# A change to a kernel

A Trainium2 kernel in raw Bass. Each change is traced through the code before it is run; then its result is given, and at the end why.

## The inputs

From the reference program:

~~~python
kernel_name = 'mk_seq_preln_d1_jaxref_r8_be47e3'
~~~

The reference program's inputs, by name, type and shape:

~~~text
L0_attn_x: float32 [2, 1024, 128]
L0_attn_Wq: float32 [128, 128]
L0_attn_bq: float32 [128]
L0_attn_Wk: float32 [128, 128]
L0_attn_bk: float32 [128]
L0_attn_Wv: float32 [128, 128]
L0_attn_bv: float32 [128]
L0_attn_Wo: float32 [128, 128]
L0_attn_bo: float32 [128]
L0_ffn_Wq: float32 [128, 128]
L0_ffn_bq: float32 [128]
L0_ffn_Wk: float32 [128, 128]
L0_ffn_bk: float32 [128]
L0_ffn_Wv: float32 [128, 128]
L0_ffn_bv: float32 [128]
L0_ffn_Wp: float32 [128, 128]
L0_ffn_bp: float32 [128]
L0_ffn_Wr: float32 [15, 128]
L0_ffn_br: float32 [15]
L0_ffn_Ws: float32 [2, 128]
L0_ffn_bs: float32 [2]
L0_ffn_temperature: float32 [16, 1, 1]
L0_ffn_query_embedding: float32 [16, 1, 8]
~~~

## The kernel

This version passes the check below. Parts that the changes do not touch are left out, as marked.

~~~python
import concourse.bass as bass
from concourse import mybir
from contextlib import ExitStack
F32 = mybir.dt.float32
BF16 = mybir.dt.bfloat16
ALU = mybir.AluOpType
ACT = mybir.ActivationFunctionType
AX = mybir.AxisListType
B, S, D, H = 2, 1024, 128, 16
DH = D // H
TILES = S // 128
HALF = 512
PAIRS = H // 2
SEGMENTS = 2 * B
ALL_PAIRS = SEGMENTS * PAIRS
NG = H - 1
TOP = 3
EPS = 1e-5
COMBOS = 6
CROWS = COMBOS * DH
MROWS = 3 * DH
MAIN_PARTS = {"q": (0, 0, 1), "k": (1, 0, 0)}
VROW = DH + 1
VPAIR = 2 * TILES * VROW
AHEAD = 4
FIRST_STEPS = (2, 1, 2, 1, 2, 1, 2, 1)
W_COLS = {}
_at = 0
for _name, _n in (("q1", D), ("k1", D), ("v1", D), ("o1", D), ("q2", D), ("k2", D), ("v2", D),
                  ("p2", D + NG + 2), ("ident", D), ("same_head", D)):
    W_COLS[_name] = (_at, _at + _n)
    _at += _n
W_WIDTH = _at
COLS = ["bq1", "bk1", "bq2", "bk2", "qe", "temp"]
R_COLS = {}
# ... lines 36 to 38 left out
    _at += _n
R_WIDTH = _at
OUTW = D + NG + 2
EXTRA = {}
def _plan():
    def put(at, kind, g, n):
        EXTRA[at] = (kind, g, n)
    for at, kind, n in (((1, 0), "t", 0), ((1, 1), "t", 1), ((1, 2), "q", 0), ((1, 3), "q", 1),
                        ((1, 6), "k", 0), ((1, 7), "k", 1), ((2, 0), "v", 0), ((2, 1), "v", 1)):
        put(at, kind, 1, n)
    for b in range(B):
        p = PAIRS * (b + 1) + 1
        for s, kind, n in ((1, "y", 0), (2, "y", 1), (8, "t", 0), (9, "t", 1), (10, "q", 0), (11, "q", 1),
                           (14, "n", 0), (15, "n", 1), (16, "k", 0), (17, "k", 1), (18, "v", 0), (19, "v", 1)):
            put((p + s // TILES, s % TILES), kind, b if kind == "y" else B + b, n)
    for n in range(3):
        put((ALL_PAIRS - 1, n + 1), "z", 0, n)
_plan()
SUMS_STEP, SUMS_AT = 6, [PAIRS, 2 * PAIRS, ALL_PAIRS - 2]
TURN_STEP = 5
def later(p, s, steps):
    return (p + (s + steps) // TILES, (s + steps) % TILES)
def extra_at(p, s):
    return [EXTRA[p, s]] if isinstance(p, int) and (p, s) in EXTRA else []
def extras_before(p, s=0):
    return sum(at < (p, s) for at in EXTRA)
# ... lines 65 to 67 left out
def moe_attention_program(nc, x, wmat, wcol, wrow, out, qc, kc, os_, rs_):
    ctx = ExitStack()
    with ctx:
        def sb(name, shape, dt=F32):
            return ctx.enter_context(nc.sbuf_tensor(name, shape, dt))
        def sem(name):
            return ctx.enter_context(nc.semaphore(name))
        X = sb("X", [128, B, TILES, D])
        W = sb("W", [128, W_WIDTH])
        C = sb("C", [128, len(COLS)])
        R = sb("R", [128, R_WIDTH])
# ... lines 79 to 84 left out
        stats = sb("stats", [128, TILES, 6])
        mv = sb("mv", [128, TILES, 2])
        var = sb("var", [128, TILES])
        half_neg = sb("half_neg", [128, TILES])
        rstd = sb("rstd", [128, TILES])
        neg_mean = sb("neg_mean", [128, TILES])
        shift = sb("shift", [128, TILES])
        XN = sb("XN", [128, TILES, D])
        XNT = sb("XNT", [128, S])
        QT = sb("QT", [128, S])
        QR = sb("QR", [128, S])
        KR = sb("KR", [128, S])
        QB = sb("QB", [128, 3, S], BF16)
        KB = sb("KB", [128, 3, S], BF16)
        SQ = sb("SQ", [128, S])
        N2 = sb("N2", [128, S])
        LN2 = sb("LN2", [128, S])
        Y = sb("Y", [128, S])
        VA = sb("VA", [128, ALL_PAIRS, VPAIR])
        STQ = sb("STQ", [128, 2, 2, S], BF16)
        STK = sb("STK", [128, 2, S], BF16)
        MXQ = sb("MXQ", [128, 2, 2, S], BF16)
        MXK = sb("MXK", [128, 2, S], BF16)
        VR = sb("VR", [128, 2, VPAIR])
        NM = sb("NM", [128, 2, 2 * TILES])
        NB = sb("NB", [2 * TILES, 2, 2, 128], BF16)
        PT = sb("PT", [128, 2, 4, HALF])
        E = sb("E", [128, 2, HALF])
        ON = sb("ON", [128, S])
        DEN = sb("DEN", [128, S])
        DC = sb("DC", [128, 128])
        RC = sb("RC", [128, 128])
        RDEN = sb("RDEN", [128, S])
        ONN = sb("ONN", [128, S])
        Z = sb("Z", [128, TILES, OUTW])
        GL = sb("GL", [128, TILES, NG + 2])
        GE = sb("GE", [128, TILES, NG + 2])
        GM = sb("GM", [128, 2, TILES])
        T8 = sb("T8", [128, TILES, 8])
        GS = sb("GS", [128, 2, TILES])
        GR = sb("GR", [128, 2, TILES])
        G3 = sb("G3", [128, 3, TILES])
        SW = sb("SW", [128, TILES, 2])
        gate = sb("gate", [128, TILES])
        ST = ctx.enter_context(nc.psum_tensor("ST", [128, 2, HALF], F32))
        MX = ctx.enter_context(nc.psum_tensor("MX", [128, 2, 2 * HALF], F32))
        PV = ctx.enter_context(nc.psum_tensor("PV", [128, HALF], F32))
        XB = ctx.enter_context(nc.psum_tensor("XB", [128, HALF], F32))
        last_bank = [ST[:, 0, :], ST[:, 1, :], XB[:, :]]
        first_bank = {("t", 0): ST[:, 0, :], ("t", 1): ST[:, 1, :], ("q", 0): MX[:, 0, 0:HALF],
                      ("q", 1): MX[:, 0, HALF:], ("k", 0): MX[:, 1, 0:HALF], ("k", 1): MX[:, 1, HALF:],
                      ("v", 0): XB[:, :], ("v", 1): PV[:, :]}
        FIRST = [("t", 0), ("t", 1), ("q", 0), ("k", 0), ("q", 1), ("k", 1), ("v", 0), ("v", 1)]
# ... lines 138 to 145 left out
        small_ready = sem("small_ready")
# ... lines 147 to 149 left out
        st_ready, exp_done = sem("st_ready"), sem("exp_done")
        mx_ready, mx_taken = sem("mx_ready"), sem("mx_taken")
        nm_first, nm_ready = sem("nm_first"), sem("nm_ready")
        pv_done, evac = sem("pv_done"), sem("evac")
        e_store = [sem(f"e_store{u}") for u in range(2)]
        first_full = sem("first_full")
        xb_full = sem("xb_full")
        stats_dve, var_ready, ln_pool = sem("stats_dve"), sem("var_ready"), sem("ln_pool")
        xn_first, xn_ready = sem("xn_first"), sem("xn_ready")
        xnt_ready = sem("xnt_ready")
        q_first, q_rest, q_second = sem("q_first"), sem("q_rest"), sem("q_second")
        k_first, k_rest, k_second = sem("k_first"), sem("k_rest"), sem("k_second")
        v_ready, sq_act, n_act = sem("v_ready"), sem("sq_act"), sem("n_act")
        q_third, k_third, q_pool = sem("q_third"), sem("k_third"), sem("q_pool")
        first_main, first_rest = sem("first_main"), sem("first_rest")
        main_stored, rest_stored = sem("main_stored"), sem("rest_stored")
        on_loaded, dc_loaded, dc_ready, rc_stored, r_loaded = (sem("on_loaded"), sem("dc_loaded"),
                                                               sem("dc_ready"), sem("rc_stored"), sem("r_loaded"))
        on_ready, last_dve = sem("on_ready"), sem("last_dve")
        biased, y_taken = sem("biased"), sem("y_taken")
        z_ready, z_taken = sem("z_ready"), sem("z_taken")
        g_dve, g_act, out_ready, out_stored = sem("g_dve"), sem("g_act"), sem("out_ready"), sem("out_stored")
        ITERATIONS = ALL_PAIRS // 2
        SPANS = [(0, 1), (1, 2), (2, 4), (4, 5), (5, 6), (6, 8), (8, 9), (9, 10), (10, 15), (15, 16)]
        def xb_use(p, s):
            return p + 1 + extras_before(p, s) + (s >= TURN_STEP)
        G_STEPS, G_BEFORE = 18, 5
        block = ctx.enter_context(nc.Block())
        def wait(eng, s, value):
            if not isinstance(value, int) or value > 0:
                eng.wait_ge(s, value)
        def store_main(eng, g, q=True):
            for c, part in enumerate(MAIN_PARTS["q" if q else "k"]):
                eng.dma_start((qc if q else kc)[c, D * g:D * (g + 1), :], QB[:, part, :] if q else KB[:, 2 - part, :])\
                   .then_inc(main_stored if g else first_main, 16)
        def store_rest(eng, g, q=True):
            scratch, B3 = (qc, QB) if q else (kc, KB)
            eng.dma_start(scratch[3:6, D * g:D * (g + 1), :].rearrange("c p t -> p c t"), B3[:, :, :])\
               .then_inc(rest_stored if g else first_rest, 16)
        MAIN, REST = 6 * 16, 2 * 16
        @block.sync
        def _(sp):
# ... lines 192 to 216 left out
            def store_result(p, u):
                for hh in range(2):
                    for qh in range(2):
                        g = 2 * hh + qh
                        sp.dma_start(os_[bass.ds(2 * p + hh, 1), qh], E[32 * g:32 * g + VROW, u, :])\
                          .then_inc(e_store[u], 16)
            def pair(p, u, first=False, left=3):
                if left >= 1:
                    if not first:
                        sp.wait_ge(pv_done, TILES * p)
                    load_scores(p + 1, 1 - u)
                if not first:
                    sp.wait_ge(evac, p)
                    store_result(p - 1, 1 - u)
                if left >= 3:
                    sp.wait_ge(mx_ready, 2 * TILES * (p + 2))
                    load_max(p + 3, 1 - u)
                if left >= 1:
                    sp.wait_ge(nm_ready, p + 2)
                    load_shift(1 - u)
# ... lines 237 to 274 left out
                with sp.Fori(4 * g + 2, 4 * g + 6) as k:
                    pair(2 * k + 1, 1)
                    pair(2 * k + 2, 0)
            for left in (2, 1, 0):
                p = ALL_PAIRS - 1 - left
                pair(p, p % 2, left=left)
            sp.wait_ge(evac, ALL_PAIRS)
            store_result(ALL_PAIRS - 1, 1)
            for b in range(B):
                sp.wait_ge(out_ready, b + 1)
                sp.dma_start(out[b * S:(b + 1) * S].rearrange("(t p) c -> p t c", p=128), X[:, b])\
                  .then_inc(out_stored, 16)
            sp.wait_ge(out_stored, 16 * B)
            sp.wait_ge(rc_stored, 16 * 3)
            for u in range(2):
                sp.wait_ge(e_store[u], ALL_PAIRS // 2 * 64)
        @block.tensor
        def _(pe):
            def maxima(pm, u, qt, it):
                if qt == 0 and isinstance(pm, int) and pm == 0:
                    pe.wait_ge(ld_first, 12 * 16)
                elif qt == 0:
                    pe.wait_ge(ld_mx[u], 64 * (it + u))
                for hh in range(2):
                    wait(pe, mx_taken, 2 * TILES * pm + 2 * qt + hh - 1)
                    for kh in range(2):
                        here = slice(kh * HALF, (kh + 1) * HALF)
                        last = nc.tensor.matmul(MX[:, hh, here], MXQ[:, u, hh, qt * 128:(qt + 1) * 128],
                                                MXK[:, u, here], start=True, stop=True)
                    last.then_inc(mx_ready, 1)
            bank_use = [None]
            def wait_bank(turned):
                if bank_use[0] is None:
                    wait(pe, nm_ready, turned)
                    return
                kind, g, n = bank_use[0]
                if kind == "q" and g >= B:
                    pe.wait_ge(sq_act, 2 * (g - B) + n + 1)
                elif kind == "n":
                    pe.wait_ge(n_act, 4 * (g - B) + n + 1)
                else:
                    reader = {"t": xnt_ready, "q": q_rest, "k": k_rest, "v": v_ready, "y": y_taken, "z": z_taken}
                    pe.wait_ge(reader[kind], 2 * g + n + 1)
                bank_use[0] = None
            def turn_maxima(pm, u):
                pe.wait_ge(mx_taken, 2 * TILES * pm + 2 * TILES)
                wait_bank(pm)
                nc.tensor.transpose(XB[0:2 * TILES, 0:128], NM[:, u, :], w["ident"]).then_inc(xb_full, 1)
# ... lines 323 to 330 left out
            def values(p, u, s):
                pe.wait_ge(exp_done, 4 * TILES * p + 4 * s + 4)
                if s == 0:
                    wait(pe, evac, p)
                for j in range(4):
                    half, hh = j // 2, j % 2
                    g = 2 * hh + half
                    v = (hh * TILES + s) * VROW
                    last = nc.tensor.matmul(PV[32 * g:32 * g + VROW, :], VR[:, u, v:v + VROW],
                                            PT[:, s % 2, j, :], start=(s == 0), stop=(s == TILES - 1))
                last.then_inc(pv_done, 1)
            def pair(p, u, it, first=False, left=2):
                pe.wait_ge(ld_st[u], 80 * it + 80)
                pe.wait_ge(ld_m[u], 64 * it + 64)
                for s in range(TILES):
                    if s == TURN_STEP and left >= 1:
                        turn_maxima(p + 1, 1 - u)
                    scores(p, u, s, 0)
                    for i, (ahead, qt) in enumerate(due(s, first)):
                        if i == 1:
                            scores(p, u, s, 1)
                        if ahead <= left:
                            maxima(p + ahead, (u + ahead) % 2, qt, it + (u + ahead) // 2)
                    if len(due(s, first)) == 1:
                        scores(p, u, s, 1)
                    if s > 0:
                        values(p, u, s - 1)
                    elif not first:
                        values(p - 1, 1 - u, TILES - 1)
                    for kind, g, n in extra_at(p, s):
                        wait_bank(min(p + 1 + (s >= TURN_STEP), ALL_PAIRS))
                        tile(kind, g, n, XB[:, :]).then_inc(xb_full, 1)
                        bank_use[0] = (kind, g, n)
            def body(it, first=False, last=False):
                pair(2 * it, 0, it, first, left=1 if last else 2)
                pair(2 * it + 1, 1, it, left=0 if last else 2)
            def tile(kind, g, n, to):
# ... lines 368 to 375 left out
                        last = nc.tensor.transpose(to[:, t * 128:(t + 1) * 128], XN[:, 4 * n + t, :], w["ident"])
# ... lines 377 to 383 left out
                        last = nc.tensor.matmul(to[:, t * 128:(t + 1) * 128], XNT[:, k * 128:(k + 1) * 128],
                                                w[f"v{layer}"], start=True, stop=True)
                elif kind == "n":
                    pe.wait_ge(sq_act, 2 * (g - B) + n + 1)
                    last = nc.tensor.matmul(to, w["same_head"], SQ[:, here], start=True, stop=True)
                elif kind == "y":
                    pe.wait_ge(on_ready, g + 1)
                    for t in range(4):
                        k = 4 * n + t
                        last = nc.tensor.matmul(to[:, t * 128:(t + 1) * 128], ONN[:, k * 128:(k + 1) * 128],
                                                w["o1"], start=True, stop=True)
                else:
                    pe.wait_ge(on_ready, B + g + 1)
                    for t in range(3 * n, min(3 * n + 3, TILES)):
                        last = nc.tensor.matmul(to[:, t % 3 * OUTW:(t % 3 + 1) * OUTW],
                                                ONN[:, t * 128:(t + 1) * 128], w["p2"], start=True, stop=True)
                return last
            pe.wait_ge(w_loaded, 48)
            pe.wait_ge(scaled, 2)
            for kind, n in FIRST:
                tile(kind, 0, n, first_bank[kind, n]).then_inc(first_full, 1)
# ... lines 405 to 412 left out
                    wait_bank(2 * lo + 1)
                    with pe.Fori(lo, hi) as it:
                        body(it)
            values(ALL_PAIRS - 1, 1, TILES - 1)
            pe.wait_ge(exp_done, 4 * TILES * ALL_PAIRS)
            for n in range(3):
                tile("z", 1, n, last_bank[n]).then_inc(z_ready, 1)
        @block.scalar
        def _(act):
            def pair(p, u, it, first=False):
                for s in range(TILES):
                    step = TILES * p + s
                    for j in range(4):
                        n = 4 * step + j
                        act.wait_ge(st_ready, n + 1)
                        if j == 0:
                            wait(act, pv_done, step - 1)
                        nc.scalar.activation(PT[:, s % 2, j, :], ST[:, j % 2, :], ACT.Exp).then_inc(exp_done, 1)
                        if s == 1 and j == 1 and not first:
                            copy_out(p, 1 - u, 64 * (it - 1 + u))
                    for name, g, n in act_extras.pop((p, s), []) if isinstance(p, int) else []:
                        act_extra(name, g, n, p, s)
# ... lines 435 to 438 left out
            def body(it, first=False):
                pair(2 * it, 0, it, first)
                pair(2 * it + 1, 1, it)
            def act_extra(name, g, n, p, s, full=None):
# ... lines 443 to 469 left out
                elif name == "q second":
                    act.wait_ge(q_rest, 2 * g + n + 1)
                    nc.scalar.copy(QB[:, 1, here], QR[:, here]).then_inc(q_second, 1)
                elif name == "k second":
                    act.wait_ge(k_rest, 2 * g + n + 1)
                    nc.scalar.copy(KB[:, 1, here], KR[:, here]).then_inc(k_second, 1)
                elif name == "n":
                    nc.scalar.copy(N2[:, here], src).then_inc(n_act, 1)
                elif name == "rsqrt":
                    r = g - B
                    act.wait_ge(n_act, 4 * r + 2)
                    nc.scalar.activation(LN2[:, :], N2[:, :], ACT.Ln).then_inc(n_act, 1)
                    act.wait_ge(n_act, 4 * r + 3)
                    nc.scalar.activation(Y[:, :], LN2[:, :], ACT.Exp, scale=-0.5).then_inc(n_act, 1)
                elif name == "gates":
                    gates(g)
            def gates(b):
                act.wait_ge(g_dve, G_STEPS * b + G_BEFORE)
                nc.scalar.activation(GE[:, :, :], GL[:, :, :], ACT.Exp).then_inc(g_act, 1)
            act.wait_ge(x_loaded[0], 16)
            act.wait_ge(ln_pool, 2)
# ... lines 491 to 506 left out
            for (p, s), (kind, g, n) in sorted(EXTRA.items()):
                after = later(p, s, 1)
                if kind in ("t", "q", "k", "n"):
                    act_extras.setdefault((p, s), []).append((kind, g, n))
                if kind == "k" or (kind == "q" and g < B):
                    act_extras.setdefault(after, []).append((kind + " second", g, n))
                if kind == "n" and n == 1:
                    act_extras.setdefault(after, []).append(("rsqrt", g, n))
                if kind == "z" and n == 2:
                    act_extras.setdefault(after, []).append(("gates", g, n))
            for lo, hi in SPANS:
# ... lines 518 to 526 left out
        def _(dve):
            def maximum(pm, u, qt):
                for hh in range(2):
                    dve.wait_ge(mx_ready, 2 * TILES * pm + 2 * qt + hh + 1)
                    c = hh * TILES + qt
                    nc.vector.tensor_reduce(NM[:, u, c:c + 1], MX[:, hh, :], AX.X, ALU.max, negate=True)\
                      .then_inc(mx_taken, 1)
            def split_maxima(pm, u, stored, use):
                dve.wait_ge(xb_full, use + 1)
                wait(dve, ld_m[u], stored)
                nc.vector.tensor_copy(NB[:, u, 0, :], XB[0:2 * TILES, 0:128]).then_inc(nm_first, 1)
                dve.wait_ge(nm_first, pm + 1)
                nc.vector.tensor_tensor(NB[:, u, 1, :], XB[0:2 * TILES, 0:128], NB[:, u, 0, :], ALU.subtract)\
                  .then_inc(nm_ready, 1)
            def pair(p, u, it, extras, left=2, first=False):
                for s in range(TILES):
                    if s == TURN_STEP and left >= 1:
                        split_maxima(p + 1, 1 - u, 64 * (it + u), p + 1 + extras)
                    for ahead, qt in due(s, first):
                        if ahead <= left:
                            maximum(p + ahead, (u + ahead) % 2, qt)
                    for kind, g, n in norm_steps.get((p, s), []) if isinstance(p, int) else []:
                        if kind == "stats":
                            token_stats(g, g - B, n)
                        else:
                            norm(g)
                    if s == SUMS_STEP and isinstance(p, int) and p in SUMS_AT:
                        reciprocals(SUMS_AT.index(p))
                    for kind, g, n in extra_at(p, s):
                        use = xb_use(p, s)
                        extras += 1
                        if kind in ("q", "k", "v", "y", "z"):
                            dve_extra(kind, g, n, XB[:, :], use)
                        if kind == "z" and n == 2:
                            gates(0)
            def body(it, extras, first=False, last=False):
                pair(2 * it, 0, it, extras, left=1 if last else 2, first=first)
                if isinstance(it, int):
                    extras = extras_before(2 * it + 1)
                pair(2 * it + 1, 1, it, extras, left=0 if last else 2)
            def dve_extra(kind, g, n, src, use=None, full=None):
                layer = 1 if g < B else 2
                here = slice(n * HALF, (n + 1) * HALF)
                if kind in ("q", "k"):
                    if kind == "q" and layer == 2:
                        return
                    dve.wait_ge(q_first if kind == "q" else k_first, 2 * g + n + 1)
                    rest, part = (QR, QB[:, 0, here]) if kind == "q" else (KR, KB[:, 2, here])
                    bias = qbias[:, :] if kind == "q" else col[f"bk{layer}"]
                    nc.vector.scalar_tensor_tensor(rest[:, here], src, bias, part, ALU.add, ALU.subtract)\
                      .then_inc(q_rest if kind == "q" else k_rest, 1)
                    return
                if full is None:
                    dve.wait_ge(xb_full, use + 1)
                else:
                    dve.wait_ge(first_full, full + 1)
                if kind == "v":
                    for t in range(4):
                        where = VA[:, PAIRS * g:PAIRS * (g + 1), :]\
                            .rearrange("p j (e k d) -> p j e k d", e=2, k=TILES)[:, :, :, 4 * n + t, 0:DH]\
                            .rearrange("p j e d -> p (j e) d")
                        last = nc.vector.tensor_tensor(
                            where, src[:, t * 128:(t + 1) * 128].rearrange("p (h d) -> p h d", d=DH),
                            row[f"bv{layer}"].rearrange("p (h d) -> p h d", d=DH), ALU.add)
                    last.then_inc(v_ready, 1)
                elif kind == "y":
                    dve.wait_ge(biased, g + 1)
                    Xh = X[:, g, 4 * n:4 * n + 4, :].rearrange("p t c -> p (t c)")
                    nc.vector.tensor_tensor(Xh, src, Xh, ALU.add).then_inc(y_taken, 1)
                elif kind == "z":
                    take_z(n, src)
            def take_z(n, src):
                m = min(3, TILES - 3 * n)
                return nc.vector.tensor_copy(Z[:, 3 * n:3 * n + m, :],
                                             src[:, 0:m * OUTW].rearrange("p (t c) -> p t c", t=m))\
                         .then_inc(z_taken, 1)
# ... lines 603 to 620 left out
            def gates(b):
                steps = [0]
                def then(ins):
                    steps[0] += 1
                    ins.then_inc(g_dve, 1)
                    dve.wait_ge(g_dve, G_STEPS * b + steps[0])
                if b == 1:
                    for n in range(3):
                        dve.wait_ge(z_ready, n + 1)
                        take_z(n, last_bank[n])
                dve.wait_ge(z_taken, 3 * b + 3)
                then(nc.vector.tensor_tensor(GL[:, :, :], Z[:, :, D:OUTW],
                                             row["brs"].unsqueeze(1).to_broadcast([128, TILES, NG + 2]), ALU.add))
                part = [slice(0, NG), slice(NG, NG + 2)]
                for i in range(2):
                    then(nc.vector.tensor_reduce(GM[:, i, :], GL[:, :, part[i]], AX.X, ALU.max))
                for i in range(2):
                    n = part[i].stop - part[i].start
                    then(nc.vector.tensor_tensor(GL[:, :, part[i]], GL[:, :, part[i]],
                                                 GM[:, i, :].unsqueeze(2).to_broadcast([128, TILES, n]),
                                                 ALU.subtract))
                assert steps[0] == G_BEFORE
                dve.wait_ge(g_act, b + 1)
                for t in range(TILES):
                    last = nc.vector.max(T8[:, t, :], GE[:, t, 0:NG])
                then(last)
                for i in range(2):
                    then(nc.vector.tensor_reduce(GS[:, i, :], GE[:, :, part[i]], AX.X, ALU.add))
                then(nc.vector.reciprocal(GR[:, :, :], GS[:, :, :]))
                then(nc.vector.tensor_reduce(G3[:, 0, :], T8[:, :, 0:TOP], AX.X, ALU.add))
                then(nc.vector.tensor_tensor(G3[:, 0, :], G3[:, 0, :], GR[:, 0, :], ALU.mult))
                then(nc.vector.tensor_tensor(SW[:, :, :], GE[:, :, part[1]],
                                             GR[:, 1, :].unsqueeze(2).to_broadcast([128, TILES, 2]), ALU.mult))
                then(nc.vector.tensor_tensor(G3[:, 1, :], SW[:, :, 0], SW[:, :, 1], ALU.add))
                then(nc.vector.tensor_tensor(G3[:, 1, :], G3[:, 1, :], SW[:, :, 0], ALU.mult))
                then(nc.vector.tensor_tensor(G3[:, 2, :], G3[:, 0, :], SW[:, :, 1], ALU.mult))
                then(nc.vector.tensor_scalar(G3[:, 1, :], G3[:, 1, :], 2.0, None, ALU.mult))
                then(nc.vector.tensor_scalar(G3[:, 2, :], G3[:, 2, :], 2.0 * TOP, None, ALU.mult))
                then(nc.vector.tensor_tensor(gate[:, :], G3[:, 1, :], G3[:, 2, :], ALU.add))
                dve.wait_ge(biased, B + b + 1)
                for t in range(TILES):
                    last = nc.vector.scalar_tensor_tensor(X[:, b, t, :], Z[:, t, 0:D], gate[:, t:t + 1],
                                                          X[:, b, t, :], ALU.mult, ALU.add)
                last.then_inc(out_ready, 1)
                assert steps[0] == G_STEPS, steps[0]
# ... lines 666 to 679 left out
            for full, (kind, n) in enumerate(FIRST):
                if kind in ("q", "k"):
                    dve_extra(kind, 0, n, first_bank[kind, n], full=full)
            dve.wait_ge(ones_ready, 1)
            for full, (kind, n) in enumerate(FIRST):
                if kind == "v":
                    dve_extra(kind, 0, n, first_bank[kind, n], full=full)
            nc.vector.memset(STQ[:].bitcast(F32), 0.0).then_inc(fill_ready, 1)
            for qt in range(TILES):
                maximum(0, 0, qt)
            split_maxima(0, 0, 0, 0)
            nc.vector.memset(PV[:, :], 0.0).then_inc(pv_zero, 1)
            dve.wait_ge(small_act, 2)
            nc.vector.scalar_tensor_tensor(head_scale[:, :], col["temp"], 0.0, soft[:, 2:3], ALU.max, ALU.add)\
              .then_inc(small_ready, 1)
# ... lines 695 to 711 left out
                else:
                    with dve.Fori(lo, hi) as it:
                        body(it, extras)
            dve.wait_ge(on_loaded, 3 * 32 + 64)
            nc.vector.reciprocal(RDEN[:, :], DEN[:, :]).then_inc(last_dve, 1)
            dve.wait_ge(last_dve, 1)
            nc.vector.tensor_tensor(ONN[:, :], ON[:, :], RDEN[:, :], ALU.mult).then_inc(on_ready, 1)
            gates(1)
        @block.gpsimd
        def _(pool):
            nc.gpsimd.memset(VA[:, :, :], 1.0).then_inc(ones_ready, 1)
            def norm(g, b):
                pool.wait_ge(var_ready, 2 * g + 1)
                if g == 1:
                    pool.wait_ge(xn_first, TILES)
                elif g > 1:
                    pool.wait_ge(xn_ready, g - 1)
                nc.gpsimd.tensor_tensor(rstd[:, :], var[:, :], half_neg[:, :], ALU.pow).then_inc(ln_pool, 1)
                pool.wait_ge(ln_pool, 2 * g + 1)
                pool.wait_ge(var_ready, 2 * g + 2)
                nc.gpsimd.tensor_tensor(shift[:, :], neg_mean[:, :], rstd[:, :], ALU.mult).then_inc(ln_pool, 1)
                if g == 0:
                    return
# ... lines 735 to 746 left out
            def store(g, q):
                store_main(pool, g, q)
                store_rest(pool, g, q)
            def queries2(g):
                k = [9 * (g - B)]
                def then(ins):
                    k[0] += 1
                    ins.then_inc(q_pool, 1)
                    pool.wait_ge(q_pool, k[0])
                pool.wait_ge(n_act, 4 * (g - B) + 4)
                then(nc.gpsimd.tensor_tensor(LN2[:, :], Y[:, :], Y[:, :], ALU.mult))
                then(nc.gpsimd.tensor_tensor(LN2[:, :], LN2[:, :], N2[:, :], ALU.mult))
                then(nc.gpsimd.tensor_scalar(LN2[:, :], LN2[:, :], -0.5, 1.5, ALU.mult, ALU.add))
                then(nc.gpsimd.tensor_tensor(Y[:, :], Y[:, :], LN2[:, :], ALU.mult))
                then(nc.gpsimd.tensor_tensor(QT[:, :], QT[:, :], Y[:, :], ALU.mult))
                then(nc.gpsimd.tensor_scalar(QT[:, :], QT[:, :], col["qe"], head_scale[:, :], ALU.add, ALU.mult))
                then(nc.gpsimd.tensor_scalar(QB[:, 0, :], QT[:, :], 1.0, 1.0, ALU.mult, ALU.mult))
                then(nc.gpsimd.tensor_tensor(QR[:, :], QT[:, :], QB[:, 0, :], ALU.subtract))
                then(nc.gpsimd.tensor_scalar(QB[:, 1, :], QR[:, :], 1.0, 1.0, ALU.mult, ALU.mult))
                nc.gpsimd.tensor_tensor(QB[:, 2, :], QR[:, :], QB[:, 1, :], ALU.subtract).then_inc(q_third, 1)
                pool.wait_ge(q_third, g + 1)
# ... lines 768 to 774 left out
            def reload(e):
                for u in range(2):
                    pool.wait_ge(e_store[u], 256 * e + 256)
                wait(pool, on_ready, e)
                for qh in range(2):
                    here = slice(qh * HALF, (qh + 1) * HALF)
                    src = os_[H * e:H * (e + 1), qh]
                    pool.dma_start(ON[:, here], src[:, 0:DH, :]).then_inc(on_loaded, 16)
                    if e == SEGMENTS - 1:
                        pool.dma_start(DEN[:, here], src[:, DH:VROW, :].to_broadcast([H, DH, HALF]))\
                            .then_inc(on_loaded, 16)
            def divide(e):
                heads = slice(H * e, H * (e + 1))
                pool.dma_start(DC[:, :], os_[heads, :, DH, :].rearrange("h a (k n) -> (h a) k n", n=128))\
                    .then_inc(dc_loaded, 16)
                pool.wait_ge(dc_ready, e + 1)
                pool.dma_start(rs_[heads].rearrange("h (k n) -> (h k) n", n=128), RC[:, :]).then_inc(rc_stored, 16)
                pool.wait_ge(rc_stored, 16 * e + 16)
                pool.dma_start(RDEN[:, :], rs_[heads].unsqueeze(1).to_broadcast([H, DH, S])).then_inc(r_loaded, 16)
                pool.wait_ge(r_loaded, 16 * e + 16)
                pool.wait_ge(on_loaded, 32 * e + 32)
                nc.gpsimd.tensor_tensor(ONN[:, :], ON[:, :], RDEN[:, :], ALU.mult).then_inc(on_ready, 1)
# ... lines 797 to 816 left out
                store(B + b, False)
            reload(2)
            divide(2)
            reload(3)
_INS = ["x", "wmat", "wcol", "wrow"]
def kernel(**inputs):
    import numpy as np
# ... lines 824 to 827 left out
    L2 = {n: a["L0_ffn_" + n] for n in ("Wq", "bq", "Wk", "bk", "Wv", "bv", "Wp", "bp", "Wr", "br", "Ws", "bs",
                                         "temperature", "query_embedding")}
    f = np.float32
    eye = np.eye(D, dtype=f)
    heads = np.kron(np.eye(H, dtype=f), np.ones((DH, DH), f))
    arrays = {
        "x": np.ascontiguousarray(L1["x"].reshape(B * S, D)),
        "wmat": np.ascontiguousarray(np.concatenate(
            [L1["Wq"].T, L1["Wk"].T, L1["Wv"].T, L1["Wo"].T, L2["Wq"].T, L2["Wk"].T, L2["Wv"].T,
             L2["Wp"].T, L2["Wr"].T, L2["Ws"].T, eye, heads], axis=1)),
        "wcol": np.ascontiguousarray(np.stack(
            [L1["bq"], L1["bk"], L2["bq"], L2["bk"], L2["query_embedding"].reshape(D),
             np.repeat(L2["temperature"].reshape(H), DH)], axis=1)),
# ... lines 841 to 844 left out
    args = [nc.dram_tensor(n, arrays[n].shape, F32, kind="ExternalInput").ap() for n in _INS]
    args.append(nc.dram_tensor("out", (B * S, D), F32, kind="ExternalOutput").ap())
    args.append(nc.dram_tensor("q_parts", (COMBOS, SEGMENTS * D, S), BF16).ap())
    args.append(nc.dram_tensor("k_parts", (COMBOS, SEGMENTS * D, S), BF16).ap())
    args.append(nc.dram_tensor("head_sums", (SEGMENTS * H, 2, VROW, HALF), F32).ap())
    args.append(nc.dram_tensor("reciprocals", (SEGMENTS * H, S), F32).ap())
# ... lines 851 to 854 left out
~~~

## The check

Each version is built for the chip and then run in the instruction-level simulator with its race detector on. The run must end, and the outputs must be finite and agree with the reference within bounds. A version can fail by a data race, a semaphore race, a deadlock, NaN or inf, wrong values, a read of memory that it has not written, or a refusal by the build. The simulator fills memory that was never written with NaN and refuses most reads of bytes that still belong to an earlier tile.

## Change 1, to the kernel above

~~~diff
--- before.py
+++ after.py
@@ -27,7 +27,7 @@
 W_COLS = {}
 _at = 0
 for _name, _n in (("q1", D), ("k1", D), ("v1", D), ("o1", D), ("q2", D), ("k2", D), ("v2", D),
-                  ("p2", D + NG + 2), ("ident", D), ("same_head", D)):
+                  ("p2", D + NG + 2), ("ident", D), ("heads", H), ("sums", 4)):
     W_COLS[_name] = (_at, _at + _n)
     _at += _n
 W_WIDTH = _at
@@ -39,6 +39,7 @@
     _at += _n
 R_WIDTH = _at
 OUTW = D + NG + 2
+LAST = D - 2 * DH
 EXTRA = {}
 def _plan():
     def put(at, kind, g, n):
@@ -48,8 +49,9 @@
         put(at, kind, 1, n)
     for b in range(B):
         p = PAIRS * (b + 1) + 1
-        for s, kind, n in ((1, "y", 0), (2, "y", 1), (8, "t", 0), (9, "t", 1), (10, "q", 0), (11, "q", 1),
-                           (14, "n", 0), (15, "n", 1), (16, "k", 0), (17, "k", 1), (18, "v", 0), (19, "v", 1)):
+        for s, kind, n in ((2, "y", 0), (3, "y", 1), (9, "t", 0), (10, "t", 1), (11, "q", 0), (12, "q", 1),
+                           (14, "n", 0), (15, "k", 0), (16, "k", 1), (18, "v", 0), (19, "v", 1),
+                           (22, "r", 0), (23, "r", 1)):
             put((p + s // TILES, s % TILES), kind, b if kind == "y" else B + b, n)
     for n in range(3):
         put((ALL_PAIRS - 1, n + 1), "z", 0, n)
@@ -85,7 +87,7 @@
         stats = sb("stats", [128, TILES, 6])
         mv = sb("mv", [128, TILES, 2])
         var = sb("var", [128, TILES])
-        half_neg = sb("half_neg", [128, TILES])
+        half_neg = sb("half_neg", [128, TILES * H])
         rstd = sb("rstd", [128, TILES])
         neg_mean = sb("neg_mean", [128, TILES])
         shift = sb("shift", [128, TILES])
@@ -97,9 +99,9 @@
         QB = sb("QB", [128, 3, S], BF16)
         KB = sb("KB", [128, 3, S], BF16)
         SQ = sb("SQ", [128, S])
-        N2 = sb("N2", [128, S])
-        LN2 = sb("LN2", [128, S])
-        Y = sb("Y", [128, S])
+        N2 = sb("N2", [128, TILES * H])
+        RN = sb("RN", [128, TILES * H])
+        RH = sb("RH", [128, S])
         VA = sb("VA", [128, ALL_PAIRS, VPAIR])
         STQ = sb("STQ", [128, 2, 2, S], BF16)
         STK = sb("STK", [128, 2, S], BF16)
@@ -115,6 +117,8 @@
         DC = sb("DC", [128, 128])
         RC = sb("RC", [128, 128])
         RDEN = sb("RDEN", [128, S])
+        WL = sb("WL", [128, 2, 2 * OUTW])
+        RS = sb("RS", [128, TILES, 2])
         ONN = sb("ONN", [128, S])
         Z = sb("Z", [128, TILES, OUTW])
         GL = sb("GL", [128, TILES, NG + 2])
@@ -130,7 +134,8 @@
         MX = ctx.enter_context(nc.psum_tensor("MX", [128, 2, 2 * HALF], F32))
         PV = ctx.enter_context(nc.psum_tensor("PV", [128, HALF], F32))
         XB = ctx.enter_context(nc.psum_tensor("XB", [128, HALF], F32))
-        last_bank = [ST[:, 0, :], ST[:, 1, :], XB[:, :]]
+        last_bank = [XB[:, :], MX[:, 0, 0:HALF], MX[:, 0, HALF:]]
+        pair_bank = [ST[:, 0, :], ST[:, 1, :], MX[:, 1, 0:HALF], MX[:, 1, HALF:], PV[:, :], *last_bank]
         first_bank = {("t", 0): ST[:, 0, :], ("t", 1): ST[:, 1, :], ("q", 0): MX[:, 0, 0:HALF],
                       ("q", 1): MX[:, 0, HALF:], ("k", 0): MX[:, 1, 0:HALF], ("k", 1): MX[:, 1, HALF:],
                       ("v", 0): XB[:, :], ("v", 1): PV[:, :]}
@@ -160,12 +165,17 @@
         q_first, q_rest, q_second = sem("q_first"), sem("q_rest"), sem("q_second")
         k_first, k_rest, k_second = sem("k_first"), sem("k_rest"), sem("k_second")
         v_ready, sq_act, n_act = sem("v_ready"), sem("sq_act"), sem("n_act")
+        rn_ready, q_normed = sem("rn_ready"), sem("q_normed")
         q_third, k_third, q_pool = sem("q_third"), sem("k_third"), sem("q_pool")
         first_main, first_rest = sem("first_main"), sem("first_rest")
         main_stored, rest_stored = sem("main_stored"), sem("rest_stored")
         on_loaded, dc_loaded, dc_ready, rc_stored, r_loaded = (sem("on_loaded"), sem("dc_loaded"),
                                                                sem("dc_ready"), sem("rc_stored"), sem("r_loaded"))
-        on_ready, last_dve = sem("on_ready"), sem("last_dve")
+        on_ready = sem("on_ready")
+        wl_zero, wl_loaded = sem("wl_zero"), sem("wl_loaded")
+        last_loaded = [sem(f"last_loaded{half}") for half in range(2)]
+        last_inverse, last_ready = sem("last_inverse"), sem("last_ready")
+        pair_ready, rs_ready, pair_added = sem("pair_ready"), sem("rs_ready"), sem("pair_added")
         biased, y_taken = sem("biased"), sem("y_taken")
         z_ready, z_taken = sem("z_ready"), sem("z_taken")
         g_dve, g_act, out_ready, out_stored = sem("g_dve"), sem("g_act"), sem("out_ready"), sem("out_stored")
@@ -275,19 +285,30 @@
                 with sp.Fori(4 * g + 2, 4 * g + 6) as k:
                     pair(2 * k + 1, 1)
                     pair(2 * k + 2, 0)
+            sp.wait_ge(wl_zero, 1)
+            for hh in range(2):
+                for half in range(2):
+                    at, head = 32 * (2 * hh + half), DH * (H - 2 + hh)
+                    sp.dma_start(WL[at:at + DH, half, hh * OUTW:(hh + 1) * OUTW],
+                                 wmat[head:head + DH, W_COLS["p2"][0]:W_COLS["p2"][1]]).then_inc(wl_loaded, 16)
             for left in (2, 1, 0):
                 p = ALL_PAIRS - 1 - left
                 pair(p, p % 2, left=left)
-            sp.wait_ge(evac, ALL_PAIRS)
-            store_result(ALL_PAIRS - 1, 1)
+            sp.wait_ge(on_ready, SEGMENTS - 1)
+            for u in range(2):
+                sp.wait_ge(e_store[u], 64 * (ALL_PAIRS // 2 - u))
+            heads = slice(H * (SEGMENTS - 1), H * SEGMENTS - 2)
+            for qh in range(2):
+                here = slice(qh * HALF, (qh + 1) * HALF)
+                sp.dma_start(DEN[0:LAST, here], os_[heads, qh, DH:VROW, :].to_broadcast([H - 2, DH, HALF]))\
+                  .then_inc(last_loaded[qh], 16)
+                sp.dma_start(ON[0:LAST, here], os_[heads, qh, 0:DH, :]).then_inc(last_loaded[qh], 16)
             for b in range(B):
                 sp.wait_ge(out_ready, b + 1)
                 sp.dma_start(out[b * S:(b + 1) * S].rearrange("(t p) c -> p t c", p=128), X[:, b])\
                   .then_inc(out_stored, 16)
             sp.wait_ge(out_stored, 16 * B)
             sp.wait_ge(rc_stored, 16 * 3)
-            for u in range(2):
-                sp.wait_ge(e_store[u], ALL_PAIRS // 2 * 64)
         @block.tensor
         def _(pe):
             def maxima(pm, u, qt, it):
@@ -311,7 +332,9 @@
                 if kind == "q" and g >= B:
                     pe.wait_ge(sq_act, 2 * (g - B) + n + 1)
                 elif kind == "n":
-                    pe.wait_ge(n_act, 4 * (g - B) + n + 1)
+                    pe.wait_ge(n_act, g - B + 1)
+                elif kind == "r":
+                    pe.wait_ge(q_normed, 2 * (g - B) + n + 1)
                 else:
                     reader = {"t": xnt_ready, "q": q_rest, "k": k_rest, "v": v_ready, "y": y_taken, "z": z_taken}
                     pe.wait_ge(reader[kind], 2 * g + n + 1)
@@ -384,8 +407,16 @@
                         last = nc.tensor.matmul(to[:, t * 128:(t + 1) * 128], XNT[:, k * 128:(k + 1) * 128],
                                                 w[f"v{layer}"], start=True, stop=True)
                 elif kind == "n":
-                    pe.wait_ge(sq_act, 2 * (g - B) + n + 1)
-                    last = nc.tensor.matmul(to, w["same_head"], SQ[:, here], start=True, stop=True)
+                    pe.wait_ge(sq_act, 2 * (g - B) + 2)
+                    for t in range(TILES):
+                        last = nc.tensor.matmul(to[:, t * H:(t + 1) * H], SQ[:, t * 128:(t + 1) * 128], w["heads"],
+                                                start=True, stop=True)
+                elif kind == "r":
+                    pe.wait_ge(rn_ready, g - B + 1)
+                    for t in range(4):
+                        k = 4 * n + t
+                        last = nc.tensor.matmul(to[:, t * 128:(t + 1) * 128], RH[:, k * D:(k + 1) * D], w["ident"],
+                                                start=True, stop=True)
                 elif kind == "y":
                     pe.wait_ge(on_ready, g + 1)
                     for t in range(4):
@@ -393,10 +424,15 @@
                         last = nc.tensor.matmul(to[:, t * 128:(t + 1) * 128], ONN[:, k * 128:(k + 1) * 128],
                                                 w["o1"], start=True, stop=True)
                 else:
-                    pe.wait_ge(on_ready, B + g + 1)
+                    rows = D if g == 0 else LAST
+                    if g == 0:
+                        pe.wait_ge(on_ready, B + 1)
                     for t in range(3 * n, min(3 * n + 3, TILES)):
+                        if g == 1:
+                            pe.wait_ge(last_ready, 1 + t // 4)
                         last = nc.tensor.matmul(to[:, t % 3 * OUTW:(t % 3 + 1) * OUTW],
-                                                ONN[:, t * 128:(t + 1) * 128], w["p2"], start=True, stop=True)
+                                                ONN[0:rows, t * 128:(t + 1) * 128], w["p2"][0:rows],
+                                                start=True, stop=True)
                 return last
             pe.wait_ge(w_loaded, 48)
             pe.wait_ge(scaled, 2)
@@ -413,10 +449,23 @@
                     wait_bank(2 * lo + 1)
                     with pe.Fori(lo, hi) as it:
                         body(it)
-            values(ALL_PAIRS - 1, 1, TILES - 1)
-            pe.wait_ge(exp_done, 4 * TILES * ALL_PAIRS)
+            wait_bank(ALL_PAIRS)
             for n in range(3):
                 tile("z", 1, n, last_bank[n]).then_inc(z_ready, 1)
+            values(ALL_PAIRS - 1, 1, TILES - 1)
+            pe.wait_ge(wl_loaded, 64)
+            pe.wait_ge(evac, ALL_PAIRS)
+            for t in range(TILES):
+                nc.tensor.matmul(PV[:, 2 * t:2 * t + 2], E[:, 1, t % 4 * 128:(t % 4 + 1) * 128],
+                                 w["sums"][:, t // 4 * 2:t // 4 * 2 + 2], start=True, stop=True)\
+                  .then_inc(pair_ready, 1)
+            for t in range(TILES):
+                if t == 4:
+                    pe.wait_ge(rs_ready, 1)
+                if t >= 5:
+                    pe.wait_ge(z_taken, 3 + t - 4)
+                nc.tensor.matmul(pair_bank[t][:, 0:2 * OUTW], E[:, 1, t % 4 * 128:(t % 4 + 1) * 128],
+                                 WL[:, t // 4, :], start=True, stop=True).then_inc(pair_ready, 1)
         @block.scalar
         def _(act):
             def pair(p, u, it, first=False):
@@ -474,13 +523,8 @@
                     act.wait_ge(k_rest, 2 * g + n + 1)
                     nc.scalar.copy(KB[:, 1, here], KR[:, here]).then_inc(k_second, 1)
                 elif name == "n":
-                    nc.scalar.copy(N2[:, here], src).then_inc(n_act, 1)
-                elif name == "rsqrt":
-                    r = g - B
-                    act.wait_ge(n_act, 4 * r + 2)
-                    nc.scalar.activation(LN2[:, :], N2[:, :], ACT.Ln).then_inc(n_act, 1)
-                    act.wait_ge(n_act, 4 * r + 3)
-                    nc.scalar.activation(Y[:, :], LN2[:, :], ACT.Exp, scale=-0.5).then_inc(n_act, 1)
+                    wait(act, rn_ready, g - B)
+                    nc.scalar.copy(N2[:, :], src[:, 0:TILES * H]).then_inc(n_act, 1)
                 elif name == "gates":
                     gates(g)
             def gates(b):
@@ -510,8 +554,6 @@
                     act_extras.setdefault((p, s), []).append((kind, g, n))
                 if kind == "k" or (kind == "q" and g < B):
                     act_extras.setdefault(after, []).append((kind + " second", g, n))
-                if kind == "n" and n == 1:
-                    act_extras.setdefault(after, []).append(("rsqrt", g, n))
                 if kind == "z" and n == 2:
                     act_extras.setdefault(after, []).append(("gates", g, n))
             for lo, hi in SPANS:
@@ -555,7 +597,7 @@
                     for kind, g, n in extra_at(p, s):
                         use = xb_use(p, s)
                         extras += 1
-                        if kind in ("q", "k", "v", "y", "z"):
+                        if kind in ("q", "k", "v", "y", "z", "r"):
                             dve_extra(kind, g, n, XB[:, :], use)
                         if kind == "z" and n == 2:
                             gates(0)
@@ -593,6 +635,8 @@
                     dve.wait_ge(biased, g + 1)
                     Xh = X[:, g, 4 * n:4 * n + 4, :].rearrange("p t c -> p (t c)")
                     nc.vector.tensor_tensor(Xh, src, Xh, ALU.add).then_inc(y_taken, 1)
+                elif kind == "r":
+                    nc.vector.tensor_tensor(QT[:, here], src, QT[:, here], ALU.mult).then_inc(q_normed, 1)
                 elif kind == "z":
                     take_z(n, src)
             def take_z(n, src):
@@ -624,11 +668,10 @@
                     steps[0] += 1
                     ins.then_inc(g_dve, 1)
                     dve.wait_ge(g_dve, G_STEPS * b + steps[0])
-                if b == 1:
-                    for n in range(3):
-                        dve.wait_ge(z_ready, n + 1)
-                        take_z(n, last_bank[n])
-                dve.wait_ge(z_taken, 3 * b + 3)
+                if b == 0:
+                    dve.wait_ge(z_taken, 3)
+                else:
+                    dve.wait_ge(pair_added, 2 * TILES)
                 then(nc.vector.tensor_tensor(GL[:, :, :], Z[:, :, D:OUTW],
                                              row["brs"].unsqueeze(1).to_broadcast([128, TILES, NG + 2]), ALU.add))
                 part = [slice(0, NG), slice(NG, NG + 2)]
@@ -685,6 +728,7 @@
                 if kind == "v":
                     dve_extra(kind, 0, n, first_bank[kind, n], full=full)
             nc.vector.memset(STQ[:].bitcast(F32), 0.0).then_inc(fill_ready, 1)
+            nc.vector.memset(WL[:, :, :], 0.0).then_inc(wl_zero, 1)
             for qt in range(TILES):
                 maximum(0, 0, qt)
             split_maxima(0, 0, 0, 0)
@@ -712,10 +756,32 @@
                 else:
                     with dve.Fori(lo, hi) as it:
                         body(it, extras)
-            dve.wait_ge(on_loaded, 3 * 32 + 64)
-            nc.vector.reciprocal(RDEN[:, :], DEN[:, :]).then_inc(last_dve, 1)
-            dve.wait_ge(last_dve, 1)
-            nc.vector.tensor_tensor(ONN[:, :], ON[:, :], RDEN[:, :], ALU.mult).then_inc(on_ready, 1)
+            for half in range(2):
+                here = slice(half * HALF, (half + 1) * HALF)
+                dve.wait_ge(last_loaded[half], 32)
+                nc.vector.reciprocal(RDEN[0:LAST, here], DEN[0:LAST, here]).then_inc(last_inverse, 1)
+                dve.wait_ge(last_inverse, half + 1)
+                nc.vector.tensor_tensor(ONN[0:LAST, here], ON[0:LAST, here], RDEN[0:LAST, here], ALU.mult)\
+                  .then_inc(last_ready, 1)
+            for n in range(3):
+                dve.wait_ge(z_ready, n + 1)
+                take_z(n, last_bank[n])
+            dve.wait_ge(pair_ready, TILES)
+            nc.vector.reciprocal(RS[:, :, :], PV[:, 0:2 * TILES].rearrange("p (t h) -> p t h", h=2)).then_inc(rs_ready, 1)
+            dve.wait_ge(rs_ready, 1)
+            dve.wait_ge(z_taken, 6)
+            for i in range(TILES + 1):
+                for hh in range(2):
+                    t = i - hh
+                    if not 0 <= t < TILES:
+                        continue
+                    if hh == 0:
+                        dve.wait_ge(pair_ready, TILES + t + 1)
+                    else:
+                        dve.wait_ge(pair_added, max(1, 2 * t))
+                    nc.vector.scalar_tensor_tensor(Z[:, t, :], pair_bank[t][:, hh * OUTW:(hh + 1) * OUTW],
+                                                   RS[:, t, hh:hh + 1], Z[:, t, :], ALU.mult, ALU.add)\
+                      .then_inc(pair_added, 1)
             gates(1)
         @block.gpsimd
         def _(pool):
@@ -726,7 +792,7 @@
                     pool.wait_ge(xn_first, TILES)
                 elif g > 1:
                     pool.wait_ge(xn_ready, g - 1)
-                nc.gpsimd.tensor_tensor(rstd[:, :], var[:, :], half_neg[:, :], ALU.pow).then_inc(ln_pool, 1)
+                nc.gpsimd.tensor_tensor(rstd[:, :], var[:, :], half_neg[:, 0:TILES], ALU.pow).then_inc(ln_pool, 1)
                 pool.wait_ge(ln_pool, 2 * g + 1)
                 pool.wait_ge(var_ready, 2 * g + 2)
                 nc.gpsimd.tensor_tensor(shift[:, :], neg_mean[:, :], rstd[:, :], ALU.mult).then_inc(ln_pool, 1)
@@ -748,17 +814,18 @@
                 store_main(pool, g, q)
                 store_rest(pool, g, q)
             def queries2(g):
-                k = [9 * (g - B)]
+                k = [5 * (g - B)]
                 def then(ins):
                     k[0] += 1
                     ins.then_inc(q_pool, 1)
                     pool.wait_ge(q_pool, k[0])
-                pool.wait_ge(n_act, 4 * (g - B) + 4)
-                then(nc.gpsimd.tensor_tensor(LN2[:, :], Y[:, :], Y[:, :], ALU.mult))
-                then(nc.gpsimd.tensor_tensor(LN2[:, :], LN2[:, :], N2[:, :], ALU.mult))
-                then(nc.gpsimd.tensor_scalar(LN2[:, :], LN2[:, :], -0.5, 1.5, ALU.mult, ALU.add))
-                then(nc.gpsimd.tensor_tensor(Y[:, :], Y[:, :], LN2[:, :], ALU.mult))
-                then(nc.gpsimd.tensor_tensor(QT[:, :], QT[:, :], Y[:, :], ALU.mult))
+                pool.wait_ge(n_act, g - B + 1)
+                then(nc.gpsimd.tensor_tensor(RN[:, :], N2[:, :], half_neg[:, :], ALU.pow))
+                nc.gpsimd.tensor_scalar(RH[:, :].rearrange("p (k d) -> p k d", d=DH),
+                                        RN[:, :].unsqueeze(2).to_broadcast([128, TILES * H, DH]),
+                                        1.0, 1.0, ALU.mult, ALU.mult).then_inc(rn_ready, 1)
+                pool.wait_ge(q_normed, 2 * (g - B) + 2)
+                pool.wait_ge(small_ready, 4)
                 then(nc.gpsimd.tensor_scalar(QT[:, :], QT[:, :], col["qe"], head_scale[:, :], ALU.add, ALU.mult))
                 then(nc.gpsimd.tensor_scalar(QB[:, 0, :], QT[:, :], 1.0, 1.0, ALU.mult, ALU.mult))
                 then(nc.gpsimd.tensor_tensor(QR[:, :], QT[:, :], QB[:, 0, :], ALU.subtract))
@@ -780,9 +847,6 @@
                     here = slice(qh * HALF, (qh + 1) * HALF)
                     src = os_[H * e:H * (e + 1), qh]
                     pool.dma_start(ON[:, here], src[:, 0:DH, :]).then_inc(on_loaded, 16)
-                    if e == SEGMENTS - 1:
-                        pool.dma_start(DEN[:, here], src[:, DH:VROW, :].to_broadcast([H, DH, HALF]))\
-                            .then_inc(on_loaded, 16)
             def divide(e):
                 heads = slice(H * e, H * (e + 1))
                 pool.dma_start(DC[:, :], os_[heads, :, DH, :].rearrange("h a (k n) -> (h a) k n", n=128))\
@@ -817,7 +881,6 @@
                 store(B + b, False)
             reload(2)
             divide(2)
-            reload(3)
 _INS = ["x", "wmat", "wcol", "wrow"]
 def kernel(**inputs):
     import numpy as np
@@ -829,12 +892,16 @@
                                          "temperature", "query_embedding")}
     f = np.float32
     eye = np.eye(D, dtype=f)
-    heads = np.kron(np.eye(H, dtype=f), np.ones((DH, DH), f))
+    heads = np.kron(np.eye(H, dtype=f), np.ones((DH, 1), f))
+    sums = np.zeros((D, 2, 2), f)
+    for hh in range(2):
+        for half in range(2):
+            sums[32 * (2 * hh + half) + DH, half, hh] = 1
     arrays = {
         "x": np.ascontiguousarray(L1["x"].reshape(B * S, D)),
         "wmat": np.ascontiguousarray(np.concatenate(
             [L1["Wq"].T, L1["Wk"].T, L1["Wv"].T, L1["Wo"].T, L2["Wq"].T, L2["Wk"].T, L2["Wv"].T,
-             L2["Wp"].T, L2["Wr"].T, L2["Ws"].T, eye, heads], axis=1)),
+             L2["Wp"].T, L2["Wr"].T, L2["Ws"].T, eye, heads, sums.reshape(D, 4)], axis=1)),
         "wcol": np.ascontiguousarray(np.stack(
             [L1["bq"], L1["bk"], L2["bq"], L2["bk"], L2["query_embedding"].reshape(D),
              np.repeat(L2["temperature"].reshape(H), DH)], axis=1)),
~~~

### Trace

1. The diff, hunk by hunk.
- `W_COLS`: `same_head` (128 columns) becomes `heads` (16) and `sums` (4).
- `LAST = 112`.
- `_plan`: steps move, one `n` and two `r` replace two `n`.
- `half_neg` grows to 128 columns; `N2`, `RN` are [128,128], `RH` is [128,1024]; `LN2`, `Y` go.
- New `WL` [128,2,290], `RS` [128,8,2].
- `last_bank` becomes XB, MX0 low, MX0 high; `pair_bank` lists all 8 banks.
- New semaphores `rn_ready`, `q_normed`, `wl_*`, `last_*`, `pair_*`, `rs_ready`.
- SP: loads `WL`, drops the last `store_result`, loads `DEN`/`ON` rows 0:112.
- PE: waits and tiles for `n`, `r`, `z`; a tail of matmuls from `E[:, 1]`.
- ACT: one `n` copy, `rsqrt` gone.
- DVE: `r` multiply, `WL` memset, tail with `RS` and `Z`.
- Pool: `pow` into `RN`, broadcast into `RH`, wait on `small_ready`; `reload(3)` gone.
- Host: `heads` [128,16], `sums`.

2. Plan. For b=0, p=9: y at (9,2),(9,3); t (10,1),(10,2); q (10,3),(10,4); n (10,6); k (10,7),(11,0); v (11,2),(11,3); r (11,6),(11,7). For b=1 add 8 pairs: 17 to 19. SPANS (4,5),(5,6) cover pairs 8 to 11 and (8,9),(9,10) cover 16 to 19. The lines that unroll them are mostly left out; the passing plan already had `v` in pair 11. The final `r` at (11,7) is followed by `wait_bank(2 * lo + 1)` before the `Fori`, which waits `q_normed >= 2`. That covers XB before the next transpose.

3. XB chain. n at (10,6) follows the turn at step 5, so it waits `nm_ready >= 12`. k at (10,7) waits `n_act >= 1`, given by the single ACT copy. r0 at (11,6) waits `nm_ready`, r1 waits `q_normed >= 1`. DVE reads after `xb_full >= use + 1`; `extras_before` follows `EXTRA`. The eight `n` matmuls use disjoint 16-column slices with `start=True, stop=True`, so nothing accumulates.

4. Query norm. `SQ` is [feature, token]; `SQ_t.T @ heads` gives N2[token, t·16+h]. `RH[p, (t·16+h)·8+d]` holds the inverse norm, and `RH_k.T @ ident` gives [feature, token] for tile k, matching `QT[:, here]`. `RH` is rewritten for g=3 only after Pool passed `q_normed >= 2`, which follows both r reads of g=2. `N2` rewrite: `wait(act, rn_ready, 1)`, later than the `pow`. Is the DVE read of `QT` ordered after ACT's write? That write is in the left-out part of `act_extra`; the chain `sq_act`, `n_act`, `rn_ready`, `xb_full` follows the q step. `q_pool` count: `pow` plus four `then` calls gives 5, matching `5 * (g - B)`.

5. Does Pool block the r tile? PE waits `rn_ready` at (11,6). Pool's order before `queries2` is in left-out lines 797 to 816. `queries2` formerly needed `n_act` from about (11,1) and now from (10,6); it ends after (11,7), while pair 16 is the consumer. The printed lines show no cycle. `pool.wait_ge(small_ready, 4)`: one increment is printed, the rest of the count is left out. `half_neg`'s memset is also not printed, so its coverage of 128 columns cannot be read here.

6. SP tail. `e_store[0]` gets 16 even pairs, 1024 = `64 * 16`; `e_store[1]` gets pairs 1 to 29, 960 = `64 * 15`. Both are final values. `on_ready >= 3` follows `divide(2)`'s read of `ON` and `RDEN`. Heads 48 to 61 are pairs 24 to 30, all stored. `DEN` has no other user. Each `last_loaded[qh]` takes two DMAs and is waited at the full 32. The dropped end wait on `e_store` is replaced by these same totals.

7. Deadlock test in the tail. Pair 30's store needs `evac >= 31`. The ACT copy sits at (31, s=1) and needs `values(30, 7)`, issued at PE (31,0). PE then finishes pair 31 and blocks on `last_ready`. DVE finishes pair 31 including `gates(0)`, which needs ACT's gates at (31,4), reachable. SP's `DEN`/`ON` loads need nothing from PE's tail. ACT's exp for step 7 needs `st_ready` and `pv_done >= 254`, both issued before the block. `values(31, 7)` comes later, then the final `copy_out` (left out) gives `evac = 32`. No cycle forms.

8. `ONN` overwrite. DVE writes `ONN[0:112]` while z tiles g=0 had read `ONN`. DVE earlier waited `xb_full` for those tiles at (31,1..3), and that increment rides on the last matmul, which the Trainium skill, "TensorE: Matmul & The Clock Gate", states finishes last. `RDEN` was last read by Pool before `on_ready = 3`, ordered through SP and `last_loaded`.

9. z g=1 banks. `wait_bank(ALL_PAIRS)`: `bank_use` is ("z",0,2), so it waits `z_taken >= 3`, freeing XB; the turn at step 5 is skipped with `left=0`. MX0 was last read by DVE maxima for pair 31 during pair 29 or 30; `turn_maxima(31)` waited `mx_taken >= 512`, the total. Tiles t=0..3 wait `last_ready >= 1`, t=4..7 wait 2. Width 3·145 = 435 fits a bank; K = 112 from partition 0.

10. Sums. `E[:, 1]` rows 32g..32g+8 hold g = 2hh+half. `sums` picks row 32(2hh+half)+8 into column half·2+hh, so tile t uses half t//4: PV[token, 2t+hh] is the denominator. The matmul reads all 128 partitions of `E`, including rows 9 to 31 of each quadrant. Are those written and finite? `copy_out` is left out. The printed `nc.vector.memset(PV[:, :], 0.0)` zeroes the gaps, which only serves a whole-bank copy; zero times zero weights is finite. PV writes follow `evac >= 32`, so ACT has left that bank.

11. Pair banks. ST0, ST1: last read by exp, and `values(31,7)` waited `exp_done >= 1024`. MX1: free per step 9. PV at t=4 waits `rs_ready`; DVE's reciprocal waits `pair_ready >= 8`. t=5,6,7 wait `z_taken >= 4,5,6` for XB, MX0 low, MX0 high. Each is a separate bank, and DVE reads bank t after `pair_ready >= 9 + t`. `WL` rows 32(2hh+half)..+8 carry `p2` rows 112+8hh in column block hh; row +8 stays zero. `wl_zero` precedes the DMAs, `wl_loaded` is waited at 64.

12. `Z` adds. Order: (0,h0)=1, (1,h0)=2, (0,h1)=3, (2,h0)=4, (1,h1)=5. Thus (t,h0) is number 2t for t ≥ 1, and (t,h1) waits `max(1, 2t)`: t=7 waits 14, satisfied by (7,h0). Total 16 matches `gates(1)`. One tensor input is in PSUM, the limit in the Trainium skill, "PSUM — Partial Sum Buffer". Is the `take_z` overwrite of `Z` ordered after `gates(0)`'s final reads of `Z`? `dve.wait_ge(last_inverse, 1)` waits on a later instruction of the same FIFO queue, and a write follows the read there; the passing version had the like `last_dve` wait. SBUF shrinks by about 5 KiB: 11.5 KiB freed against 7.4 KiB added.

13. Weighing. No printed line gives a race, a cycle or a wrong index. The riskiest new access is the 128-partition read of `E[:, 1]`, closed by `pe.wait_ge(evac, ALL_PAIRS)` and the PV memset, with `copy_out` unseen. Next come `small_ready >= 4` and `half_neg`'s fill, both depending on left-out lines. The forecast is a pass.

Verdict before the run: it passes the check (chance of passing: 66 in 100).

### Result

The version passed the check.

## Why change 1 passed

A near version failed with a data race:

~~~text
PsumBankConflict: PSUM bank conflict (core 0): DVE READ(ST) and the earlier PE WRITE(ST) both use PSUM bank 0, partitions 0-31, and nothing orders them: the earlier instruction is PE instruction #3257 and engine DVE is only synchronized with PE instructions through #3256.
Prior Instruction I-5070 :  PE Matmult out=[dt.float32@ST_set:[[1024, 128], [1, 290]]] in=[dt.float32@WL_set:[[580, 128], [1, 290]], dt.float32@E_set+512:[[1024, 128], [1, 128]]] start_tensor_calc=True stop_tensor_calc=True tile_size=(128, 128) tile_position=(0, 0)  update:S[pair_ready]++1
[cut]
~~~

From that version to this one:

~~~diff
--- before.py
+++ after.py
@@ -457,8 +457,10 @@
             pe.wait_ge(evac, ALL_PAIRS)
             for t in range(TILES):
-                nc.tensor.matmul(pair_bank[0][:, 2 * (OUTW + t):2 * (OUTW + t + 1)], E[:, 1, t % 4 * 128:(t % 4 + 1) * 128],
+                nc.tensor.matmul(PV[:, 2 * t:2 * t + 2], E[:, 1, t % 4 * 128:(t % 4 + 1) * 128],
                                  w["sums"][:, t // 4 * 2:t // 4 * 2 + 2], start=True, stop=True)\
                   .then_inc(pair_ready, 1)
             for t in range(TILES):
+                if t == 4:
+                    pe.wait_ge(rs_ready, 1)
                 if t >= 5:
                     pe.wait_ge(z_taken, 3 + t - 4)
@@ -766,6 +768,5 @@
                 take_z(n, last_bank[n])
             dve.wait_ge(pair_ready, TILES)
-            nc.vector.reciprocal(RS[:, :, :], pair_bank[0][:, 2 * OUTW:2 * (OUTW + TILES)]
-                                 .rearrange("p (t h) -> p t h", h=2)).then_inc(rs_ready, 1)
+            nc.vector.reciprocal(RS[:, :, :], PV[:, 0:2 * TILES].rearrange("p (t h) -> p t h", h=2)).then_inc(rs_ready, 1)
             dve.wait_ge(rs_ready, 1)
             dve.wait_ge(z_taken, 6)
~~~

The most fragile place is the PE tail, where the eight sums and the eight 290-column products need all eight PSUM banks while DVE reads them. The deciding rule, stated in the Trainium skill, "PSUM — Partial Sum Buffer", and applied by the message, is that two engines on one bank and quadrant must be ordered even when their columns differ.

The near version put the sums in `pair_bank[0]`, columns 290 to 305 of ST bank 0. DVE's reciprocal waited only for `pair_ready >= TILES`, the eighth sum. The next PE instruction, the t=0 product I-5070, writes 290 columns of that same bank with no wait before it. The message reports that: DVE is synchronized through #3256 and the write is #3257. The printed part does not name the DVE instruction. In the printed tail the other DVE reads of that bank follow `pair_ready >= TILES + t + 1`, which covers that write, so the reciprocal is the one read left unordered.

This version writes the sums to `PV[:, 2 * t:2 * t + 2]`, so products t=0 to 3 fill ST0, ST1 and both halves of MX1 while DVE reads PV. PV is `pair_bank[4]`, and `if t == 4: pe.wait_ge(rs_ready, 1)` holds that product until the reciprocal completes. PV without that wait was not run; it would likely raise the same conflict in PV. The skill page says such a collision on trn2 raises an error and can return wrong data. The simulator pass settles nothing about the chip.

The trace in hindsight. Step 11 decided it: "PV at t=4 waits `rs_ready`". Step 12 is false in "11.5 KiB freed against 7.4 KiB added"; its "about 5 KiB" holds as a rounding. Per partition, freed: `N2` 3584, `LN2` 4096, `Y` 4096, `W` 432, total 12,208 bytes. Added: `half_neg` 480, `RN` 512, `RH` 4096, `WL` 2320, `RS` 64, total 7,472 bytes. Net shrink is 4,736 bytes. Step 5 is one step off in "about (11,1)": the old second `n` sat at (10,7), so `later(p, s, 1)` put `rsqrt` at (11,0).

Steps 2, 4, 5, 7 and 10 rested on left-out lines; step 10 guessed a whole-bank copy in `copy_out`. The pass settles, for the simulator, that `small_ready` reaches 4, that `half_neg` is filled over 128 columns, and that all 128 partitions of `E[:, 1]` hold finite data.

To carry over. When a change packs small matmul results into spare columns of a PSUM bank that a later matmul also writes, check that the later matmul waits on the reader's semaphore or that the reader waits for the later matmul, since disjoint columns of one bank and quadrant still collide.
